# A change to a kernel

A Trainium2 kernel in raw Bass. Each change is traced through the code before it is run; then its result is given, and at the end why.

## The inputs

From the reference program:

~~~python
kernel_name = 'mk_gnn_ffn_d1_gnn_r8_44c1ef'
~~~

The reference program's inputs, by name, type and shape:

~~~text
x: float32 [6250, 256]
src: int32 [100000]
dst: int32 [100000]
edge_attr_64: float32 [100000, 64]
L0_gnn_W: float32 [256, 256]
L0_gnn_A: float32 [1, 576]
L0_ffn_Wr: float32 [256, 8]
L0_ffn_br: float32 [8]
L0_ffn_W1: float32 [8, 256, 256]
L0_ffn_b1: float32 [8, 256]
L0_ffn_g1: float32 [8, 256]
L0_ffn_be1: float32 [8, 256]
L0_ffn_m1: float32 [8, 256]
L0_ffn_v1: float32 [8, 256]
L0_ffn_W2: float32 [8, 256, 256]
L0_ffn_b2: float32 [8, 256]
L0_ffn_g2: float32 [8, 256]
L0_ffn_be2: float32 [8, 256]
L0_ffn_m2: float32 [8, 256]
L0_ffn_v2: float32 [8, 256]
L0_ffn_Wo: float32 [8, 256, 256]
L0_ffn_bo: float32 [8, 256]
~~~

## The kernel

This version passes the check below. Parts that the changes do not touch are left out, as marked.

~~~python
from contextlib import ExitStack
import concourse.bass as bass
from concourse import mybir
F32 = mybir.dt.float32
F32R = mybir.dt.float32r
BF16 = mybir.dt.bfloat16
I32 = mybir.dt.int32
U32 = mybir.dt.uint32
ALU = mybir.AluOpType
ACT = mybir.ActivationFunctionType
AX = mybir.AxisListType
NODES, EDGES, F, EDIM, EXPERTS = 6250, 100000, 256, 64, 8
NB = 125
NB_HALF = (NB + 1) // 2
BLOCKS = NODES // NB
GROUPS = BLOCKS // 2
TILES = 17
CAP = TILES * 128
ROW = F + 2
KC = F // 128
SPAN = 32
ROWS_D = EDGES // SPAN
PS = 125
CB = 5
CHUNKS = BLOCKS // CB
ALPHA, LN_EPS, BN_EPS = 0.2, 1e-5, 1e-3
FAR = 1e30
HI, LO = 0, 1
STAGED = 6
PRODUCTS = ((HI, HI), (HI, LO), (LO, HI))
NT_ROUNDS = [(0, 6), (6, 12), (12, 17)]
STEPS = {
    0: [("edges", 0)],
    1: [("nt0", 0)],
    2: [("scores", 0), ("nt1", 0)],
    3: [("nt2", 0), ("colmax", 0)],
    4: [("nodemax", 0)],
    5: [("spread", 0), ("edges", 1)],
    6: [("weights", 0), ("nt0", 1)],
    7: [("scores", 1), ("nt1", 1)],
    8: [("aggregate", 0), ("nt2", 1), ("colmax", 1)],
    9: [("nodemax", 1), ("turn", 0)],
    10: [("spread", 1), ("project", 0)],
    11: [("weights", 1)],
    13: [("aggregate", 1)],
    14: [("turn", 1)],
    15: [("project", 1)],
    16: [("moments", None)],
    17: [("normalise", None)],
    19: [("turn_x", None)],
    20: [("route", None)],
    21: [("gates", None)],
    22: [("turn_w", None)],
    23: [("base", None)],
}
SLOTS = 24
def layer_order():
    out = []
    for n in range(EXPERTS + 2):
        for layer, e in ((1, n), (2, n - 1), (3, n - 2)):
            if 0 <= e < EXPERTS:
                out.append((layer, e))
    return out
LAYERS = layer_order()
def gnn_ffn_program(nc, x, src, dst, edge_attr, gnn_W, gnn_A, Wr, br, W1, b1, g1, be1, m1, v1,
                    W2, b2, g2, be2, m2, v2, Wo, bo, out):
    table = nc.dram_tensor("table", (NODES, ROW), F32, kind="Internal").ap()
# ... lines 68 to 70 left out
    with ExitStack() as ctx:
        def sb(name, shape, dt=F32):
            return ctx.enter_context(nc.sbuf_tensor(name, shape, dt))
        def sem(name):
            return ctx.enter_context(nc.semaphore(name))
        def pair(name):
            return [sem(f"{name}{q}") for q in range(2)]
        def bank(name, dt=F32):
            return ctx.enter_context(nc.psum_tensor(name, [128, 2048 // (2 if dt == BF16 else 4)], dt))
# ... lines 80 to 89 left out
        ident = sb("ident", [128, 128])
# ... lines 91 to 105 left out
        std = sb("std", [NB, 2, CB])
# ... lines 107 to 121 left out
        XC, TR = 2 * CB * F, 2 * CB * ROW
# ... lines 123 to 125 left out
        t_edge = sb("t_edge", [128, 2, TILES])
        other = sb("other", [128, 2, NB, TILES], BF16)
        masked = sb("masked", [128, NB_HALF, TILES])
        colmax = sb("colmax", [128, NB])
# ... lines 130 to 132 left out
        spread = sb("spread", [128, TILES, 2])
        logit = sb("logit", [128, TILES])
        score = sb("score", [128, TILES])
        ex = sb("ex", [128, TILES])
        wgt = sb("wgt", [128, TILES, NB])
        den = sb("den", [NB, 2])
# ... lines 139 to 144 left out
        xn = sb("xn", [NB, 2, F])
# ... lines 146 to 149 left out
        r_inv = sb("r_inv", [NB, 2])
        r_w = sb("r_w", [NB, 2, EXPERTS])
        r_wT = aggT.rearrange("p c n -> p (c n)")[0:EXPERTS, :]
        gate = sb("gate", [NB, 2, EXPERTS])
        agg = base = xn
        h1 = sb("h1", [128, 2, 2, KC, 2 * NB], F32R)
        h2 = sb("h2", [128, 2, 2, KC, 2 * NB], F32R)
        h_mem = sb("h_mem", [128, 2, 512])
# ... lines 158 to 164 left out
        R = EXPERTS * KC
# ... lines 166 to 170 left out
        SAMPLES = EDGES // PS // SPAN
        HALF = BLOCKS * SAMPLES // 2
# ... lines 173 to 177 left out
        p_agg = bank("p_agg")
        p_nt = [bank("p_nt0", BF16), bank("p_nt1", BF16)]
        p_att = bank("p_att")
        p_mix = bank("p_mix")
# ... lines 182 to 218 left out
        other_ready = pair("other_ready")
        nt_done = sem("nt_done")
        mine_ready = sem("mine_ready")
        colmax_ready = sem("colmax_ready")
        colmax_turned = sem("colmax_turned")
        node_ready = sem("node_ready")
        spread_done = sem("spread_done")
        score_ready = sem("score_ready")
        exp_ready = sem("exp_ready")
        wgt_ready = sem("wgt_ready")
        agg_done = sem("agg_done")
        den_ready = sem("den_ready")
        agg_ready = sem("agg_ready")
        agg_turned = sem("agg_turned")
# ... lines 233 to 248 left out
        base_ready = sem("base_ready")
# ... lines 250 to 257 left out
        l3_done = sem("l3_done")
        y_added = sem("y_added")
        out_stored = sem("out_stored")
        def wait(eng, semaphore, value):
            if not isinstance(value, int) or value > 0:
                eng.wait_ge(semaphore, value)
        def over_groups(eng, attention, experts, last_expert=None):
            def group(i, attend, expert):
                for s in range(SLOTS):
                    if expert:
                        experts(i - 1, *LAYERS[s])
                    if attend:
                        for what, q in STEPS.get(s, []):
                            attention(i, what, q)
                if expert and last_expert:
                    last_expert(i - 1)
            group(0, True, False)
            with eng.Fori(1, GROUPS) as i:
                group(i, True, True)
            group(GROUPS, False, True)
        block = ctx.enter_context(nc.Block())
        @block.sync
        def _(sp):
            sp.dma_start(gw, gnn_W.rearrange("(c p) f -> p c f", p=128)).then_inc(l_gnn, 16)
            sp.dma_start(a_cols[:], gnn_A[0, 0:2 * F].rearrange("(c p) -> p c", p=128), allow_slow_non_contiguous=True).then_inc(l_gnn, 16)
            sp.dma_start(a_e[:], gnn_A[0:1, 2 * F:2 * F + EDIM].broadcast_to([128, EDIM])).then_inc(l_gnn, 16)
            sp.dma_start(xc[:, 0], x_blocks[:, 0:CB, :]).then_inc(l_x[0], 16)
            sp.dma_start(dst_all, dst.rearrange("(p n) -> p n", p=PS)).then_inc(l_dst, 16)
            sp.dma_start(xc[:, 1], x_blocks[:, CB:2 * CB, :]).then_inc(l_x[1], 16)
            for n, a in enumerate((b1, g1, be1, m1, v1, b2, g2, be2, m2, v2)):
                sp.dma_start(bn_in[:, n, :], a.rearrange("e (c p) -> (e c) p", p=128)).then_inc(l_bn, 16)
            sp.dma_start(wr[:], Wr.rearrange("(c p) e -> p c e", p=128)).then_inc(l_small, 16)
            sp.dma_start(br_row[:], br.rearrange("(o e) -> o e", o=1)).then_inc(l_small, 16)
            sp.dma_start(bo_sb[:], bo).then_inc(l_small, 16)
            def store_rows(c, q, last=False):
                sp.wait_ge(table_dots, c + 1)
                sp.dma_start(table_blocks[:, bass.ds(c * CB, CB), :], tr[:, q]).then_inc(table_stored[q], 16)
                if not last:
                    sp.dma_start(xc[:, q], x_blocks[:, bass.ds(c * CB + 2 * CB, CB), :]).then_inc(l_x[q], 16)
            sp.wait_ge(consts_ready, 1)
            with sp.Fori(0, CHUNKS // 2 - 1) as i:
                sp.wait_ge(w_split, i * STAGED)
                for n in range(STAGED):
                    w, k = (W1, W2, Wo)[n % 3], n // 3
                    sp.dma_start(w_staged[:, n], w[bass.ds(i * 2 + k, 1)].rearrange("e (c p) f -> p (e c) f", p=128)).then_inc(l_w, 16)
                for q in range(2):
                    store_rows(i * 2 + q, q)
            for q in range(2):
                store_rows(CHUNKS - 2 + q, q, last=True)
            sp.wait_ge(starts_ready, 1)
            def load_edges(i, q):
                first = sp.value_load(starts[0:1, bass.ds(i * 2 + q, 1)], min_val=0, max_val=EDGES - CAP)
                for t, of in ((src_t, src), (dst_t, dst)):
                    sp.dma_start(t[:, q, :], of[bass.ds(first, CAP)].rearrange("(p j) -> p j", j=TILES)).then_inc(edges_loaded[q], 16)
                sp.dma_start(attr[:, q], edge_attr[bass.ds(first, CAP), :].rearrange("(p j) d -> p j d", j=TILES)).then_inc(edges_loaded[q], 16)
            def load_x(i, q):
                sp.dma_start(x1[:, q, :], x[bass.ds(i * (2 * NB) + q * NB, NB), :]).then_inc(x_loaded[q], 16)
            def store_out(g):
                sp.wait_ge(y_added, g * EXPERTS + EXPERTS + 1)
                sp.dma_start(out[bass.ds(g * (2 * NB), 2 * NB), :].rearrange("(q p) f -> p q f", p=NB), acc[:]).then_inc(out_stored, 16)
            def next_loads(i):
                for q in range(2):
                    sp.wait_ge(gathered[q], i * (16 * TILES))
                    sp.wait_ge(other_ready[q], i)
                    load_edges(i, q)
                for q in range(2):
                    if q == 0:
                        sp.wait_ge(base_ready, i)
                    load_x(i, q)
            for q in range(2):
                load_edges(0, q)
                load_x(0, q)
            next_loads(1)
            with sp.Fori(2, GROUPS) as i:
                next_loads(i)
                store_out(i - 2)
            store_out(GROUPS - 2)
            store_out(GROUPS - 1)
            sp.wait_ge(out_stored, 16 * (GROUPS + 1))
        @block.gpsimd
        def _(pool):
            nc.gpsimd.memset(ones[:], 1.0)
            nc.gpsimd.memset(ident[:], 0.0)
            nc.gpsimd.memset(eps_ln[:], LN_EPS)
            nc.gpsimd.memset(eps_bn[:], BN_EPS)
            nc.gpsimd.memset(two_blocks[:], float(2 * NB))
            for q in range(2):
                nc.gpsimd.memset(block_base[:, q:q + 1], float(NB * q - 2 * NB))
            nc.gpsimd.iota(bound_row_i[:], pattern=[[NB, BLOCKS]], base=0, channel_multiplier=0)
            nc.gpsimd.iota(bound_col_i[:], pattern=[[0, 1]], base=0, channel_multiplier=NB)
            nc.gpsimd.iota(ids_i, pattern=[[1, NB], [0, TILES]], base=0, channel_multiplier=0)
            pool.drain()
            nc.gpsimd.affine_select(out=ident[:], in_=ident[:], compare_op=ALU.not_equal, fill=1.0, base=0,
                                    pattern=[[-1, 128]], channel_multiplier=1)
            nc.gpsimd.tensor_copy(bound_row[:], bound_row_i[:])
            nc.gpsimd.tensor_copy(bound_col[:], bound_col_i[:])
            nc.gpsimd.tensor_copy(node_ids.rearrange("p n j -> p (n j)"), ids_i)
            pool.drain()
            nc.gpsimd.tensor_copy(ident_b[:], ident[:]).then_inc(consts_ready, 1)
            def split_weights(i):
                for n in range(STAGED):
                    pool.wait_ge(l_w, i * (16 * STAGED) + 16 * STAGED)
                    w, k = (w1, w2, wo)[n % 3], n // 3
                    e = bass.ds(i * (2 * KC) + k * KC, KC)
                    nc.gpsimd.tensor_copy(w[:, HI, e], w_staged[:, n]).then_inc(w_hi_ready, 1)
                    pool.wait_ge(w_hi_ready, i * STAGED + n + 1)
                    nc.gpsimd.tensor_tensor(w[:, LO, e], w_staged[:, n], w[:, HI, e].bitcast(F32), ALU.subtract).then_inc(w_split, 1)
            pool.wait_ge(row_ready, 1)
            nc.gpsimd.indirect_dma_start(window, None, dst_rows, bass.IndirectOffsetOnAxis(ap=row_i[:].bitcast(U32), axis=0)).then_inc(window_loaded, 16)
            with pool.Fori(0, EXPERTS // 2) as i:
                split_weights(i)
            pool.wait_ge(w_split, 3 * EXPERTS)
            for q in range(2):
                pool.wait_ge(table_stored[q], 16 * (CHUNKS // 2))
            def gather(i, q):
                wait(pool, other_ready[q], i)
                pool.wait_ge(edges_loaded[q], i * 48 + 48)
                nc.gpsimd.tensor_tensor(block_base[:, q:q + 1], block_base[:, q:q + 1], two_blocks[:], ALU.add)
                wait(pool, agg_done, i * 2 + q - 1)
                nc.gpsimd.tensor_tensor(attr[:, q], attr[:, q], a_e[:].unsqueeze(1).broadcast_to([128, TILES, EDIM]),
                                        ALU.mult).then_inc(products_ready[q], 1)
                for j in range(TILES):
                    nc.gpsimd.indirect_dma_start(
                        rows[:, q, j, :], None, table,
                        bass.IndirectOffsetOnAxis(ap=src_t[:, q, j:j + 1].bitcast(U32), axis=0)).then_inc(gathered[q], 16)
            for q in range(2):
                gather(0, q)
            with pool.Fori(1, GROUPS) as i:
                for q in range(2):
                    gather(i, q)
        @block.scalar
        def _(act):
            act.nop().then_inc(h1_ready, 1)
            act.nop().then_inc(h2_ready, 1)
            act.nop().then_inc(out_stored, 16)
            act.wait_ge(consts_ready, 1)
            act.wait_ge(l_bn, 160)
# ... lines 395 to 397 left out
            def table_chunk(c, q):
                act.wait_ge(stats_ready, c + 1)
                nc.scalar.activation(std[:, q, :], mv[:, q, :, 1], ACT.Sqrt, bias=eps_ln[0:NB, :]).then_inc(std_ready, 1)
                act.wait_ge(rstd_ready, c + 1)
                wait(act, table_stored[q], (c - q) * 8)
                for b in range(CB):
                    last = nc.scalar.activation(tr[:, q, b, 0:F], xc[:, q, b, :], ACT.Identity,
                                                bias=nmr[:, q, b:b + 1], scale=rstd[:, q, b:b + 1])
                last.then_inc(table_rows, 1)
            for q in range(2):
                table_chunk(q, q)
            with act.Fori(1, CHUNKS // 2) as i:
                for q in range(2):
                    table_chunk(i * 2 + q, q)
            def attention(i, what, q):
                b = i * 2 + (q or 0)
                if what in ("nt0", "nt1", "nt2"):
                    r = int(what[2])
                    lo, hi = NT_ROUNDS[r]
                    act.wait_ge(nt_done, b * 3 + r + 1)
                    if r == 0:
                        wait(act, spread_done, b)
                    nc.scalar.activation(mine_T[:, lo:hi, :].rearrange("p j e -> p (j e)"),
                                         p_nt[(r) % 2][0:NB, 0:(hi - lo) * 128], ACT.Copy, bias=1.0, scale=-1.0).then_inc(mine_ready, 1)
                elif what == "weights":
                    act.wait_ge(score_ready, b + 1)
                    wait(act, wgt_ready, b)
                    nc.scalar.activation(ex[:], score[:], ACT.Exp).then_inc(exp_ready, 1)
                elif what == "aggregate":
                    act.wait_ge(den_ready, b + 1)
                    wait(act, agg_turned, b)
                    nc.scalar.activation(agg[:, q, :], p_agg[0:NB, 0:F], ACT.Copy, scale=den[:, 1:2]).then_inc(agg_ready, 1)
                elif what == "turn":
                    act.wait_ge(agg_turned, b + 1)
                    nc.scalar.activation(aggT.rearrange("p c n -> p (c n)"), p_mix[:, 0:KC * NB], ACT.Copy).then_inc(aggT_ready, 1)
                elif what == "moments":
                    act.wait_ge(moments_ready, i + 1)
                    nc.scalar.activation(lnstd[:], lnmv[:, :, 1], ACT.Sqrt, bias=eps_ln[0:NB, :]).then_inc(lnstd_ready, 1)
                elif what == "turn_x":
                    act.wait_ge(x_turned, i + 1)
                    nc.scalar.activation(xT[:, HI].rearrange("p c n -> p (c n)"), p_mix[:, 0:KC * 2 * NB], ACT.Copy).then_inc(xT_hi_ready, 1)
                elif what == "route":
                    act.wait_ge(negmax_ready, i + 1)
                    for z in range(2):
                        last = nc.scalar.activation(r_exp[:, z, :], p_mix[0:NB, z * EXPERTS:(z + 1) * EXPERTS], ACT.Exp,
                                                    bias=r_negmax[:, z:z + 1], accum_out=r_sum[:, z:z + 1])
                    last.then_inc(r_exp_ready, 1)
                elif what == "turn_w":
                    act.wait_ge(w_turned, i + 1)
                    nc.scalar.activation(r_wT, p_mix[0:EXPERTS, 0:2 * NB], ACT.Copy).then_inc(wT_ready, 1)
            def experts(g, layer, e):
                n = g * EXPERTS + e
                if layer == 3:
                    return
                done, bank_, h, full, hi_ready, lo_ready = ((l1_done, p_l1, h1, h1_full, h1_hi_ready, h1_ready),
                                                            (l2_done, p_l2, h2, h2_full, h2_hi_ready, h2_ready))[layer - 1]
                act.wait_ge(lo_ready, n + 1)
                act.wait_ge(done, n + 1)
                for m in range(KC):
                    k = e * KC + m
                    last = nc.scalar.activation(h_full[:, layer - 1, m, :], bank_[:, m * 2 * NB:(m + 1) * 2 * NB], ACT.Relu,
                                                bias=bn_cols[:, 2 * layer - 1, k:k + 1], scale=bn_cols[:, 2 * layer - 2, k:k + 1])
                last.then_inc(full, 1)
                act.wait_ge(full, n + 1)
                nc.scalar.activation(h[:, e % 2, HI], h_full[:, layer - 1], ACT.Copy).then_inc(hi_ready, 1)
            act.wait_ge(bn_cols_ready, 1)
            over_groups(act, attention, experts)
        @block.vector
        def _(v):
            V = nc.vector
            v.nop().then_inc(y_added, 1)
            V.memset(tr[:, :, :, F:F + 1], 1.0)
            v.wait_ge(l_gnn, 48)
            V.tensor_copy(a_wide, a_cols[:].unsqueeze(2).broadcast_to([128, 2 * KC, 128])).then_inc(awide_ready, 1)
            def stats(c, q):
                v.wait_ge(l_x[q], (c - q) * 8 + 16)
                for b in range(CB):
                    V.bn_stats(st6[:, q, b, :], xc[:, q, b, :])
                v.drain()
                for b in range(CB):
                    last = V.bn_aggr(mv[:, q, b, :], st6[:, q, b, :])
                last.then_inc(stats_ready, 1)
            def scale(c, q):
                v.wait_ge(std_ready, c + 1)
                V.reciprocal(rstd[:, q, :], std[:, q, :])
                v.drain()
                V.scalar_tensor_tensor(out=nmr[:, q, :], in0=mv[:, q, :, 0], scalar=-1.0, in1=rstd[:, q, :],
                                       op0=ALU.mult, op1=ALU.mult).then_inc(rstd_ready, 1)
            def dot_rows(c, q):
                v.wait_ge(table_rows, c + 1)
                for b in range(CB):
                    V.tensor_tensor_reduce(junk[:, 0, :], tr[:, q, b, 0:F], u_rows[:, 0, :], 1.0, 0.0, ALU.mult, ALU.add,
                                           dots[:, q, 0, b:b + 1])
                    V.tensor_tensor_reduce(junk[:, 1, :], tr[:, q, b, 0:F], u_rows[:, 1, :], 1.0, 0.0, ALU.mult, ALU.add,
                                           dots[:, q, 1, b:b + 1])
                    v.drain()
                V.tensor_copy(tr[:, q, :, F + 1], dots[:, q, 0, :]).then_inc(table_dots, 1)
                V.tensor_copy(sdst[:, bass.ds(c * CB, CB)], dots[:, q, 1, :])
# ... lines 496 to 500 left out
            v.drain()
            V.tensor_reduce(below_n[:], below, AX.X, ALU.add).then_inc(counts_ready, 1)
            v.wait_ge(gwT_done, 1)
            V.tensor_copy(gwT.rearrange("p c f -> p (c f)"), p_l1[:, :]).then_inc(gw_copied, 1)
# ... lines 505 to 518 left out
            v.drain()
            V.tensor_scalar(start_col[:], start_col[:], float(EDGES - CAP), None, ALU.min).then_inc(start_ready, 1)
            v.wait_ge(bn_var_ready, 1)
            V.reciprocal(bn_tmp, bn_tmp)
# ... lines 523 to 533 left out
            v.wait_ge(bn_turned, 1)
            V.tensor_copy(bn_cols.rearrange("p n k -> p (n k)"), p_l3[:, 0:4 * EXPERTS * KC]).then_inc(bn_cols_ready, 1)
            dot_rows(0, 0)
            with v.Fori(0, CHUNKS // 2 - 1) as i:
# ... lines 538 to 551 left out
            V.tensor_tensor(sdst_r[:], sdst_r[:], sdst3[:, :, 1], ALU.subtract)
            v.drain()
            V.tensor_copy(sdst3[:, :, 2], sdst_r[:])
            def attention(i, what, q):
                b = i * 2 + (q or 0)
                if what == "edges":
                    v.wait_ge(products_ready[q], i + 1)
                    V.tensor_scalar(dst_l[:], dst_t[:, q, :], block_base[:, q:q + 1], None, ALU.subtract)
                    V.tensor_reduce(s_edge[:], attr[:, q], AX.X, ALU.add)
                    v.drain()
                    wait(v, nt_done, (b - 1) * 3)
                    V.tensor_tensor(other[:, q], dst_l[:].unsqueeze(1).broadcast_to([128, NB, TILES]), node_ids[:],
                                    ALU.not_equal).then_inc(other_ready[q], 1)
                elif what == "scores":
                    v.wait_ge(other_ready[q], i + 1)
                    v.wait_ge(gathered[q], i * (16 * TILES) + 16 * TILES)
                    V.tensor_tensor(t_edge[:, q, :], rows[:, q, :, F + 1], s_edge[:], ALU.add)
                    v.drain()
                    for lo, hi in ((0, NB_HALF), (NB_HALF, NB)):
                        V.scalar_tensor_tensor(out=masked[:, 0:hi - lo], in0=other[:, q, lo:hi], scalar=-FAR,
                                               in1=t_edge[:, q, :].unsqueeze(1).broadcast_to([128, hi - lo, TILES]), op0=ALU.mult, op1=ALU.add)
                        v.drain()
                        last = V.tensor_reduce(colmax[:, lo:hi], masked[:, 0:hi - lo], AX.X, ALU.max)
                        if lo == 0:
                            v.drain()
                    last.then_inc(colmax_ready, 1)
                elif what == "nodemax":
                    v.wait_ge(colmax_turned, b + 1)
                    V.tensor_reduce(node_t[:, 0:1], p_att[0:NB, 0:128], AX.X, ALU.max)
                    V.tensor_copy(node6[:, 0:3], sdst3[:, bass.ds(b, 1), :].rearrange("p o k -> p (o k)"))
                    v.drain()
# ... lines 583 to 591 left out
                    V.tensor_copy(node6[:, 4:5], node_t[:, 3:4])
                    v.drain()
                    V.tensor_tensor(node6[:, 5:6], node_t[:, 3:4], node6[:, 4:5], ALU.subtract).then_inc(node_ready, 1)
                elif what == "spread":
                    v.wait_ge(spread_done, b + 1)
                    V.tensor_reduce(spread[:], p_att[:, 128:128 + 6 * TILES].rearrange("p (j v k) -> p j v k", v=2, k=3),
                                    AX.X, ALU.add)
                    v.drain()
                    V.tensor_tensor(logit[:], t_edge[:, q, :], spread[:, :, 0], ALU.add)
# ... lines 601 to 604 left out
                    v.drain()
                    V.tensor_scalar(score[:], logit[:], 0.0, None, ALU.min).then_inc(score_ready, 1)
                elif what == "weights":
                    v.wait_ge(exp_ready, b + 1)
                    wait(v, agg_done, b)
                    V.scalar_tensor_tensor(out=wgt[:], in0=other[:, q].rearrange("p n j -> p j n"), scalar=0.0,
                                           in1=ex[:].unsqueeze(2).broadcast_to([128, TILES, NB]),
                                           op0=ALU.is_equal, op1=ALU.mult).then_inc(wgt_ready, 1)
                elif what == "aggregate":
                    v.wait_ge(agg_done, b + 1)
                    V.tensor_scalar(den[:, 0:1], p_agg[0:NB, F:F + 1], 1e-30, None, ALU.max)
                    v.drain()
                    V.reciprocal(den[:, 1:2], den[:, 0:1]).then_inc(den_ready, 1)
                elif what == "project":
                    v.wait_ge(projected, b + 1)
                    v.wait_ge(x_loaded[q], i * 16 + 16)
                    V.tensor_tensor(x1[:, q, :], p_mix[0:NB, F:2 * F], x1[:, q, :], ALU.add).then_inc(x1_ready, 1)
                elif what == "moments":
                    v.drain()
                    for z in range(2):
# ... lines 625 to 629 left out
                elif what == "normalise":
                    v.wait_ge(lnstd_ready, i + 1)
                    wait(v, x_turned, i)
                    V.reciprocal(lnr[:], lnstd[:])
                    v.drain()
                    for z in range(2):
                        last = V.tensor_scalar(xn[:, z, :], x1[:, z, :], lnmv[:, z, 0:1], lnr[:, z:z + 1], ALU.subtract, ALU.mult)
                    last.then_inc(xn_ready, 1)
                elif what == "turn_x":
                    v.wait_ge(xT_hi_ready, i + 1)
                    V.tensor_tensor(xT[:, LO].rearrange("p c n -> p (c n)"), p_mix[:, 0:KC * 2 * NB],
                                    xT[:, HI].rearrange("p c n -> p (c n)").bitcast(F32), ALU.subtract).then_inc(xT_ready, 1)
                elif what == "route":
                    v.wait_ge(routed, i + 1)
                    V.tensor_reduce(r_negmax[:], p_mix[0:NB, 0:2 * EXPERTS].rearrange("p (q e) -> p q e", q=2), AX.X, ALU.max,
                                    negate=True).then_inc(negmax_ready, 1)
                elif what == "gates":
                    v.wait_ge(r_exp_ready, i + 1)
                    V.reciprocal(r_inv[:], r_sum[:])
# ... lines 649 to 651 left out
                    last.then_inc(r_w_ready, 1)
                elif what == "base":
                    v.wait_ge(bias_done, i + 1)
                    V.tensor_tensor(base[:], p_mix[0:NB, :].rearrange("p (q f) -> p q f", q=2), x1[:], ALU.add).then_inc(base_ready, 1)
            def add_layer(g, layer, e):
                n = g * EXPERTS + e
                if layer < 3:
                    h, hi_ready, ready = ((h1, h1_hi_ready, h1_ready), (h2, h2_hi_ready, h2_ready))[layer - 1]
                    v.wait_ge(hi_ready, n + 1)
                    V.tensor_tensor(h[:, e % 2, LO], h_full[:, layer - 1], h[:, e % 2, HI].bitcast(F32), ALU.subtract).then_inc(ready, 1)
                    return
                if e == 0:
                    V.tensor_copy(gate[:], r_w[:])
                    v.drain()
                    v.wait_ge(out_stored, g * 16 + 16)
                v.wait_ge(l3_done, n + 1)
                for z in range(2):
                    last = V.scalar_tensor_tensor(out=acc[:, z, :], in0=p_l3[0:NB, z * F:(z + 1) * F], scalar=gate[:, z, e:e + 1],
                                                  in1=(base if e == 0 else acc)[:, z, :], op0=ALU.mult, op1=ALU.add)
                last.then_inc(y_added, 1)
            def experts(g, layer, e):
                s = LAYERS.index((layer, e))
                if s > 0:
                    add_layer(g, *LAYERS[s - 1])
            def last_expert(g):
                add_layer(g, *LAYERS[-1])
            over_groups(v, attention, experts, last_expert)
        @block.tensor
        def _(pe):
            T = nc.tensor
# ... lines 682 to 694 left out
            pe.wait_ge(counts_ready, 1)
            T.matmul(p_att[0:BLOCKS, 0:1], below_n[:], ones[0:PS, 0:1], start=True, stop=True).then_inc(counts_summed, 1)
            pe.wait_ge(start_ready, 1)
            T.matmul(p_att[0:1, 64:64 + BLOCKS], start_col[:], ident[0:BLOCKS, 0:BLOCKS], start=True, stop=True).then_inc(start_turned, 1)
            pe.wait_ge(bn_rows_ready, 1)
            for n in range(4):
# ... lines 701 to 704 left out
            pe.wait_ge(bn_cols_ready, 1)
            pe.wait_ge(l_small, 48)
            def attention(i, what, q):
                b = i * 2 + (q or 0)
                if what in ("nt0", "nt1", "nt2"):
                    r = int(what[2])
                    lo, hi = NT_ROUNDS[r]
                    if r == 0:
                        pe.wait_ge(other_ready[q], i + 1)
                        wait(pe, mine_ready, b * 3)
                    if r == 2:
                        pe.wait_ge(mine_ready, b * 3 + 1)
# ... lines 717 to 719 left out
                elif what == "colmax":
                    pe.wait_ge(colmax_ready, b + 1)
                    wait(pe, score_ready, b)
                    T.transpose(p_att[0:NB, 0:128], colmax[:], ident[:]).then_inc(colmax_turned, 1)
                elif what == "spread":
                    pe.wait_ge(mine_ready, b * 3 + 3)
                    pe.wait_ge(node_ready, b + 1)
                    for j in range(TILES):
                        last = T.matmul(p_att[:, 128 + 6 * j:134 + 6 * j], mine_T[:, j, :], node6[:], start=True, stop=True)
                    last.then_inc(spread_done, 1)
                elif what == "aggregate":
                    pe.wait_ge(wgt_ready, b + 1)
                    wait(pe, agg_ready, b)
                    for j in range(TILES):
                        last = T.matmul(p_agg[0:NB, 0:F + 1], wgt[:, j, :], rows[:, q, j, 0:F + 1], start=(j == 0), stop=(j == TILES - 1))
                    last.then_inc(agg_done, 1)
                elif what == "turn":
                    pe.wait_ge(agg_ready, b + 1)
                    if q == 0:
                        wait(pe, base_ready, i)
                    else:
                        pe.wait_ge(x1_ready, b)
                    for c in range(KC):
                        last = T.transpose(p_mix[:, c * NB:(c + 1) * NB], agg[:, q, c * 128:(c + 1) * 128], ident[0:NB, 0:NB])
                    last.then_inc(agg_turned, 1)
                elif what == "project":
                    pe.wait_ge(aggT_ready, b + 1)
                    for c in range(KC):
# ... lines 748 to 767 left out
                elif what == "turn_w":
                    pe.wait_ge(r_w_ready, i + 1)
                    for z in range(2):
                        last = T.transpose(p_mix[0:EXPERTS, z * NB:(z + 1) * NB], r_w[:, z, :], ident[0:NB, 0:NB])
                    last.then_inc(w_turned, 1)
                elif what == "base":
                    pe.wait_ge(wT_ready, i + 1)
                    for z in range(2):
                        last = T.matmul(p_mix[0:NB, z * F:(z + 1) * F], r_wT[:, z * NB:(z + 1) * NB], bo_sb[:], start=True, stop=True)
                    last.then_inc(bias_done, 1)
            def experts(g, layer, e):
                n = g * EXPERTS + e
                if layer == 1:
                    if e == 0:
                        pe.wait_ge(xT_ready, g + 1)
                        pe.wait_ge(w_split, 3 * EXPERTS)
                    pe.wait_ge(h1_ready, n + 1)
                    for m in range(KC):
                        for c in range(KC):
                            for a, b in PRODUCTS:
                                last = T.matmul(p_l1[:, m * 2 * NB:(m + 1) * 2 * NB], w1[:, a, e * KC + c, m * 128:(m + 1) * 128], xT[:, b, c, :],
                                                start=(c == 0 and (a, b) == PRODUCTS[0]), stop=(c == KC - 1 and (a, b) == PRODUCTS[-1]))
                    last.then_inc(l1_done, 1)
                elif layer == 2:
                    pe.wait_ge(h2_ready, n + 1)
                    pe.wait_ge(h1_ready, n + 2)
                    for m in range(KC):
                        for c in range(KC):
                            for a, b in PRODUCTS:
                                last = T.matmul(p_l2[:, m * 2 * NB:(m + 1) * 2 * NB], w2[:, a, e * KC + c, m * 128:(m + 1) * 128], h1[:, e % 2, b, c, :],
                                                start=(c == 0 and (a, b) == PRODUCTS[0]), stop=(c == KC - 1 and (a, b) == PRODUCTS[-1]))
                    last.then_inc(l2_done, 1)
                else:
                    pe.wait_ge(y_added, n + 1)
                    pe.wait_ge(h2_ready, n + 2)
                    for z in range(2):
                        for c in range(KC):
                            for a, b in PRODUCTS:
                                last = T.matmul(p_l3[0:NB, z * F:(z + 1) * F], h2[:, e % 2, a, c, z * NB:(z + 1) * NB], wo[:, b, e * KC + c, :],
                                                start=(c == 0 and (a, b) == PRODUCTS[0]), stop=(c == KC - 1 and (a, b) == PRODUCTS[-1]))
                    last.then_inc(l3_done, 1)
            over_groups(pe, attention, experts)
_INS = ['x', 'src', 'dst', 'edge_attr_64', 'L0_gnn_W', 'L0_gnn_A', 'L0_ffn_Wr', 'L0_ffn_br', 'L0_ffn_W1', 'L0_ffn_b1',
        'L0_ffn_g1', 'L0_ffn_be1', 'L0_ffn_m1', 'L0_ffn_v1', 'L0_ffn_W2', 'L0_ffn_b2', 'L0_ffn_g2', 'L0_ffn_be2',
        'L0_ffn_m2', 'L0_ffn_v2', 'L0_ffn_Wo', 'L0_ffn_bo']
def kernel(**inputs):
# ... lines 814 to 818 left out
    for name in _INS:
        a = _np.ascontiguousarray(inputs[name])
        arrays[f"in_{name}_dram"] = a
        args.append(nc.dram_tensor(f"in_{name}_dram", a.shape, mybir.dt.from_np(a.dtype), kind="ExternalInput").ap())
    out = nc.dram_tensor("out_dram", (NODES, F), F32, kind="ExternalOutput").ap()
# ... lines 824 to 827 left out
~~~

## The check

Each version is built for the chip and then run in the instruction-level simulator with its race detector on. The run must end, and the outputs must be finite and agree with the reference within bounds. A version can fail by a data race, a semaphore race, a deadlock, NaN or inf, wrong values, a read of memory that it has not written, or a refusal by the build. The simulator fills memory that was never written with NaN and refuses most reads of bytes that still belong to an earlier tile. The race detector takes semaphore waits and drains, with what follows from them, as order. Queue order serves between TensorE's matmuls and transposes, except in the row-tile case below; on another engine it does not order a compute instruction's write after an earlier compute instruction's read, whatever the distance. It also counts as data races, when nothing orders them, two engines on one PSUM bank and 32-partition quadrant, reads included; two matmuls from different row tiles of one tiling mode into one bank and quadrant; and two Pool instructions in which different Q7 cores both read or both write the same 16 partitions, the cores being counted from each operand's start partition. A wait on an engine's compute instruction covers its earlier compute instructions. Most reads of SBUF or PSUM bytes last written under another tensor's name are refused, padding included.

## Change 1, to the kernel above

~~~diff
--- before.py
+++ after.py
@@ -29,39 +29,31 @@
 STAGED = 6
 PRODUCTS = ((HI, HI), (HI, LO), (LO, HI))
 NT_ROUNDS = [(0, 6), (6, 12), (12, 17)]
-STEPS = {
-    0: [("edges", 0)],
-    1: [("nt0", 0)],
-    2: [("scores", 0), ("nt1", 0)],
-    3: [("nt2", 0), ("colmax", 0)],
-    4: [("nodemax", 0)],
-    5: [("spread", 0), ("edges", 1)],
-    6: [("weights", 0), ("nt0", 1)],
-    7: [("scores", 1), ("nt1", 1)],
-    8: [("aggregate", 0), ("nt2", 1), ("colmax", 1)],
-    9: [("nodemax", 1), ("turn", 0)],
-    10: [("spread", 1), ("project", 0)],
-    11: [("weights", 1)],
-    13: [("aggregate", 1)],
-    14: [("turn", 1)],
-    15: [("project", 1)],
-    16: [("moments", None)],
-    17: [("normalise", None)],
-    19: [("turn_x", None)],
-    20: [("route", None)],
-    21: [("gates", None)],
-    22: [("turn_w", None)],
-    23: [("base", None)],
+SLOTS = 24
+FRAMES = 3
+BLOCK_STEPS = {
+    "edges": 0, "nt0": 1, "scores0": 1, "nt1": 1, "nt2": 2, "scores1": 2, "colmax": 4, "nodemax": 5, "spread": 6,
+    "score": 7, "exp": 7, "weights": 8, "aggregate0": 10, "aggregate1": 11, "aggregate2": 12, "den": 13, "scale": 13,
+    "turn": 14, "turned": 14, "project": 15, "residual": 16,
 }
-SLOTS = 24
-def layer_order():
-    out = []
-    for n in range(EXPERTS + 2):
-        for layer, e in ((1, n), (2, n - 1), (3, n - 2)):
-            if 0 <= e < EXPERTS:
-                out.append((layer, e))
-    return out
-LAYERS = layer_order()
+GROUP_STEPS = {
+    "moments": 28, "std": 28, "normalise": 29, "turn_x": 30, "x_hi": 30, "x_lo": 31, "route": 32, "route_max": 33,
+    "route_exp": 33, "gates": 34, "turn_w": 35, "turned_w": 35, "bias": 36, "base": 37,
+}
+AGG_PARTS = [(0, 6), (6, 12), (12, 17)]
+FIRST_LAYER = {1: 32, 2: 36, 3: 40}
+def timetable():
+    steps, layers = {}, {}
+    for name, slot in BLOCK_STEPS.items():
+        for q in range(2):
+            steps.setdefault(slot + q * (SLOTS // 2), []).append((name, q))
+    for name, slot in GROUP_STEPS.items():
+        steps.setdefault(slot, []).append((name, 0))
+    for layer, slot in FIRST_LAYER.items():
+        for e in range(EXPERTS):
+            layers[slot + 3 * e] = (layer, e)
+    return steps, layers
+STEPS, LAYERS = timetable()
 def gnn_ffn_program(nc, x, src, dst, edge_attr, gnn_W, gnn_A, Wr, br, W1, b1, g1, be1, m1, v1,
                     W2, b2, g2, be2, m2, v2, Wo, bo, out):
     table = nc.dram_tensor("table", (NODES, ROW), F32, kind="Internal").ap()
@@ -151,7 +143,8 @@
         r_w = sb("r_w", [NB, 2, EXPERTS])
         r_wT = aggT.rearrange("p c n -> p (c n)")[0:EXPERTS, :]
         gate = sb("gate", [NB, 2, EXPERTS])
-        agg = base = xn
+        base = xn
+        agg = wgt.rearrange("p j n -> p (j n)")[0:NB, 0:F]
         h1 = sb("h1", [128, 2, 2, KC, 2 * NB], F32R)
         h2 = sb("h2", [128, 2, 2, KC, 2 * NB], F32R)
         h_mem = sb("h_mem", [128, 2, 512])
@@ -219,6 +212,7 @@
         other_ready = pair("other_ready")
         nt_done = sem("nt_done")
         mine_ready = sem("mine_ready")
+        half_ready = sem("half_ready")
         colmax_ready = sem("colmax_ready")
         colmax_turned = sem("colmax_turned")
         node_ready = sem("node_ready")
@@ -261,20 +255,21 @@
         def wait(eng, semaphore, value):
             if not isinstance(value, int) or value > 0:
                 eng.wait_ge(semaphore, value)
-        def over_groups(eng, attention, experts, last_expert=None):
-            def group(i, attend, expert):
+        def over_groups(eng, attention, experts, behind=0):
+            def frame(i, ages):
                 for s in range(SLOTS):
-                    if expert:
-                        experts(i - 1, *LAYERS[s])
-                    if attend:
-                        for what, q in STEPS.get(s, []):
-                            attention(i, what, q)
-                if expert and last_expert:
-                    last_expert(i - 1)
-            group(0, True, False)
-            with eng.Fori(1, GROUPS) as i:
-                group(i, True, True)
-            group(GROUPS, False, True)
+                    for age in ages:
+                        if s + age * SLOTS - behind in LAYERS:
+                            experts(i - age, *LAYERS[s + age * SLOTS - behind])
+                    for age in ages:
+                        for what, q in STEPS.get(s + age * SLOTS, []):
+                            attention(i - age, what, q)
+            frame(0, (0,))
+            frame(1, (1, 0))
+            with eng.Fori(FRAMES - 1, GROUPS) as i:
+                frame(i, (2, 1, 0))
+            frame(GROUPS, (2, 1))
+            frame(GROUPS + 1, (2,))
         block = ctx.enter_context(nc.Block())
         @block.sync
         def _(sp):
@@ -315,24 +310,28 @@
             def store_out(g):
                 sp.wait_ge(y_added, g * EXPERTS + EXPERTS + 1)
                 sp.dma_start(out[bass.ds(g * (2 * NB), 2 * NB), :].rearrange("(q p) f -> p q f", p=NB), acc[:]).then_inc(out_stored, 16)
-            def next_loads(i):
+            def next_edges(i):
                 for q in range(2):
                     sp.wait_ge(gathered[q], i * (16 * TILES))
                     sp.wait_ge(other_ready[q], i)
                     load_edges(i, q)
+            def next_x(i):
+                sp.wait_ge(base_ready, i)
                 for q in range(2):
-                    if q == 0:
-                        sp.wait_ge(base_ready, i)
                     load_x(i, q)
             for q in range(2):
                 load_edges(0, q)
                 load_x(0, q)
-            next_loads(1)
-            with sp.Fori(2, GROUPS) as i:
-                next_loads(i)
+            next_edges(1)
+            next_edges(2)
+            next_x(1)
+            with sp.Fori(2, GROUPS - 1) as i:
+                next_edges(i + 1)
+                next_x(i)
                 store_out(i - 2)
-            store_out(GROUPS - 2)
-            store_out(GROUPS - 1)
+            next_x(GROUPS - 1)
+            for g in range(GROUPS - 3, GROUPS):
+                store_out(g)
             sp.wait_ge(out_stored, 16 * (GROUPS + 1))
         @block.gpsimd
         def _(pool):
@@ -410,7 +409,7 @@
                 for q in range(2):
                     table_chunk(i * 2 + q, q)
             def attention(i, what, q):
-                b = i * 2 + (q or 0)
+                b = i * 2 + q
                 if what in ("nt0", "nt1", "nt2"):
                     r = int(what[2])
                     lo, hi = NT_ROUNDS[r]
@@ -419,30 +418,30 @@
                         wait(act, spread_done, b)
                     nc.scalar.activation(mine_T[:, lo:hi, :].rearrange("p j e -> p (j e)"),
                                          p_nt[(r) % 2][0:NB, 0:(hi - lo) * 128], ACT.Copy, bias=1.0, scale=-1.0).then_inc(mine_ready, 1)
-                elif what == "weights":
+                elif what == "exp":
                     act.wait_ge(score_ready, b + 1)
                     wait(act, wgt_ready, b)
                     nc.scalar.activation(ex[:], score[:], ACT.Exp).then_inc(exp_ready, 1)
-                elif what == "aggregate":
+                elif what == "scale":
                     act.wait_ge(den_ready, b + 1)
                     wait(act, agg_turned, b)
-                    nc.scalar.activation(agg[:, q, :], p_agg[0:NB, 0:F], ACT.Copy, scale=den[:, 1:2]).then_inc(agg_ready, 1)
-                elif what == "turn":
+                    nc.scalar.activation(agg, p_agg[0:NB, 0:F], ACT.Copy, scale=den[:, 1:2]).then_inc(agg_ready, 1)
+                elif what == "turned":
                     act.wait_ge(agg_turned, b + 1)
                     nc.scalar.activation(aggT.rearrange("p c n -> p (c n)"), p_mix[:, 0:KC * NB], ACT.Copy).then_inc(aggT_ready, 1)
-                elif what == "moments":
+                elif what == "std":
                     act.wait_ge(moments_ready, i + 1)
                     nc.scalar.activation(lnstd[:], lnmv[:, :, 1], ACT.Sqrt, bias=eps_ln[0:NB, :]).then_inc(lnstd_ready, 1)
-                elif what == "turn_x":
+                elif what == "x_hi":
                     act.wait_ge(x_turned, i + 1)
                     nc.scalar.activation(xT[:, HI].rearrange("p c n -> p (c n)"), p_mix[:, 0:KC * 2 * NB], ACT.Copy).then_inc(xT_hi_ready, 1)
-                elif what == "route":
+                elif what == "route_exp":
                     act.wait_ge(negmax_ready, i + 1)
                     for z in range(2):
                         last = nc.scalar.activation(r_exp[:, z, :], p_mix[0:NB, z * EXPERTS:(z + 1) * EXPERTS], ACT.Exp,
                                                     bias=r_negmax[:, z:z + 1], accum_out=r_sum[:, z:z + 1])
                     last.then_inc(r_exp_ready, 1)
-                elif what == "turn_w":
+                elif what == "turned_w":
                     act.wait_ge(w_turned, i + 1)
                     nc.scalar.activation(r_wT, p_mix[0:EXPERTS, 0:2 * NB], ACT.Copy).then_inc(wT_ready, 1)
             def experts(g, layer, e):
@@ -552,8 +551,13 @@
             V.tensor_tensor(sdst_r[:], sdst_r[:], sdst3[:, :, 1], ALU.subtract)
             v.drain()
             V.tensor_copy(sdst3[:, :, 2], sdst_r[:])
+            def greatest(q, lo, hi):
+                V.scalar_tensor_tensor(out=masked[:, 0:hi - lo], in0=other[:, q, lo:hi], scalar=-FAR,
+                                       in1=t_edge[:, q, :].unsqueeze(1).broadcast_to([128, hi - lo, TILES]), op0=ALU.mult, op1=ALU.add)
+                v.drain()
+                return V.tensor_reduce(colmax[:, lo:hi], masked[:, 0:hi - lo], AX.X, ALU.max)
             def attention(i, what, q):
-                b = i * 2 + (q or 0)
+                b = i * 2 + q
                 if what == "edges":
                     v.wait_ge(products_ready[q], i + 1)
                     V.tensor_scalar(dst_l[:], dst_t[:, q, :], block_base[:, q:q + 1], None, ALU.subtract)
@@ -562,19 +566,15 @@
                     wait(v, nt_done, (b - 1) * 3)
                     V.tensor_tensor(other[:, q], dst_l[:].unsqueeze(1).broadcast_to([128, NB, TILES]), node_ids[:],
                                     ALU.not_equal).then_inc(other_ready[q], 1)
-                elif what == "scores":
+                elif what == "scores0":
                     v.wait_ge(other_ready[q], i + 1)
                     v.wait_ge(gathered[q], i * (16 * TILES) + 16 * TILES)
                     V.tensor_tensor(t_edge[:, q, :], rows[:, q, :, F + 1], s_edge[:], ALU.add)
                     v.drain()
-                    for lo, hi in ((0, NB_HALF), (NB_HALF, NB)):
-                        V.scalar_tensor_tensor(out=masked[:, 0:hi - lo], in0=other[:, q, lo:hi], scalar=-FAR,
-                                               in1=t_edge[:, q, :].unsqueeze(1).broadcast_to([128, hi - lo, TILES]), op0=ALU.mult, op1=ALU.add)
-                        v.drain()
-                        last = V.tensor_reduce(colmax[:, lo:hi], masked[:, 0:hi - lo], AX.X, ALU.max)
-                        if lo == 0:
-                            v.drain()
-                    last.then_inc(colmax_ready, 1)
+                    greatest(q, 0, NB_HALF).then_inc(half_ready, 1)
+                elif what == "scores1":
+                    v.wait_ge(half_ready, b + 1)
+                    greatest(q, NB_HALF, NB).then_inc(colmax_ready, 1)
                 elif what == "nodemax":
                     v.wait_ge(colmax_turned, b + 1)
                     V.tensor_reduce(node_t[:, 0:1], p_att[0:NB, 0:128], AX.X, ALU.max)
@@ -592,7 +592,7 @@
                     V.tensor_copy(node6[:, 4:5], node_t[:, 3:4])
                     v.drain()
                     V.tensor_tensor(node6[:, 5:6], node_t[:, 3:4], node6[:, 4:5], ALU.subtract).then_inc(node_ready, 1)
-                elif what == "spread":
+                elif what == "score":
                     v.wait_ge(spread_done, b + 1)
                     V.tensor_reduce(spread[:], p_att[:, 128:128 + 6 * TILES].rearrange("p (j v k) -> p j v k", v=2, k=3),
                                     AX.X, ALU.add)
@@ -610,12 +610,12 @@
                     V.scalar_tensor_tensor(out=wgt[:], in0=other[:, q].rearrange("p n j -> p j n"), scalar=0.0,
                                            in1=ex[:].unsqueeze(2).broadcast_to([128, TILES, NB]),
                                            op0=ALU.is_equal, op1=ALU.mult).then_inc(wgt_ready, 1)
-                elif what == "aggregate":
+                elif what == "den":
                     v.wait_ge(agg_done, b + 1)
                     V.tensor_scalar(den[:, 0:1], p_agg[0:NB, F:F + 1], 1e-30, None, ALU.max)
                     v.drain()
                     V.reciprocal(den[:, 1:2], den[:, 0:1]).then_inc(den_ready, 1)
-                elif what == "project":
+                elif what == "residual":
                     v.wait_ge(projected, b + 1)
                     v.wait_ge(x_loaded[q], i * 16 + 16)
                     V.tensor_tensor(x1[:, q, :], p_mix[0:NB, F:2 * F], x1[:, q, :], ALU.add).then_inc(x1_ready, 1)
@@ -635,11 +635,11 @@
                     for z in range(2):
                         last = V.tensor_scalar(xn[:, z, :], x1[:, z, :], lnmv[:, z, 0:1], lnr[:, z:z + 1], ALU.subtract, ALU.mult)
                     last.then_inc(xn_ready, 1)
-                elif what == "turn_x":
+                elif what == "x_lo":
                     v.wait_ge(xT_hi_ready, i + 1)
                     V.tensor_tensor(xT[:, LO].rearrange("p c n -> p (c n)"), p_mix[:, 0:KC * 2 * NB],
                                     xT[:, HI].rearrange("p c n -> p (c n)").bitcast(F32), ALU.subtract).then_inc(xT_ready, 1)
-                elif what == "route":
+                elif what == "route_max":
                     v.wait_ge(routed, i + 1)
                     V.tensor_reduce(r_negmax[:], p_mix[0:NB, 0:2 * EXPERTS].rearrange("p (q e) -> p q e", q=2), AX.X, ALU.max,
                                     negate=True).then_inc(negmax_ready, 1)
@@ -653,7 +653,7 @@
                 elif what == "base":
                     v.wait_ge(bias_done, i + 1)
                     V.tensor_tensor(base[:], p_mix[0:NB, :].rearrange("p (q f) -> p q f", q=2), x1[:], ALU.add).then_inc(base_ready, 1)
-            def add_layer(g, layer, e):
+            def experts(g, layer, e):
                 n = g * EXPERTS + e
                 if layer < 3:
                     h, hi_ready, ready = ((h1, h1_hi_ready, h1_ready), (h2, h2_hi_ready, h2_ready))[layer - 1]
@@ -669,13 +669,7 @@
                     last = V.scalar_tensor_tensor(out=acc[:, z, :], in0=p_l3[0:NB, z * F:(z + 1) * F], scalar=gate[:, z, e:e + 1],
                                                   in1=(base if e == 0 else acc)[:, z, :], op0=ALU.mult, op1=ALU.add)
                 last.then_inc(y_added, 1)
-            def experts(g, layer, e):
-                s = LAYERS.index((layer, e))
-                if s > 0:
-                    add_layer(g, *LAYERS[s - 1])
-            def last_expert(g):
-                add_layer(g, *LAYERS[-1])
-            over_groups(v, attention, experts, last_expert)
+            over_groups(v, attention, experts, behind=1)
         @block.tensor
         def _(pe):
             T = nc.tensor
@@ -705,7 +699,7 @@
             pe.wait_ge(bn_cols_ready, 1)
             pe.wait_ge(l_small, 48)
             def attention(i, what, q):
-                b = i * 2 + (q or 0)
+                b = i * 2 + q
                 if what in ("nt0", "nt1", "nt2"):
                     r = int(what[2])
                     lo, hi = NT_ROUNDS[r]
@@ -727,12 +721,13 @@
                     for j in range(TILES):
                         last = T.matmul(p_att[:, 128 + 6 * j:134 + 6 * j], mine_T[:, j, :], node6[:], start=True, stop=True)
                     last.then_inc(spread_done, 1)
-                elif what == "aggregate":
-                    pe.wait_ge(wgt_ready, b + 1)
-                    wait(pe, agg_ready, b)
-                    for j in range(TILES):
+                elif what.startswith("aggregate"):
+                    if what == "aggregate0":
+                        pe.wait_ge(wgt_ready, b + 1)
+                    for j in range(*AGG_PARTS[int(what[-1])]):
                         last = T.matmul(p_agg[0:NB, 0:F + 1], wgt[:, j, :], rows[:, q, j, 0:F + 1], start=(j == 0), stop=(j == TILES - 1))
-                    last.then_inc(agg_done, 1)
+                    if what == "aggregate2":
+                        last.then_inc(agg_done, 1)
                 elif what == "turn":
                     pe.wait_ge(agg_ready, b + 1)
                     if q == 0:
@@ -740,7 +735,7 @@
                     else:
                         pe.wait_ge(x1_ready, b)
                     for c in range(KC):
-                        last = T.transpose(p_mix[:, c * NB:(c + 1) * NB], agg[:, q, c * 128:(c + 1) * 128], ident[0:NB, 0:NB])
+                        last = T.transpose(p_mix[:, c * NB:(c + 1) * NB], agg[:, c * 128:(c + 1) * 128], ident[0:NB, 0:NB])
                     last.then_inc(agg_turned, 1)
                 elif what == "project":
                     pe.wait_ge(aggT_ready, b + 1)
@@ -770,7 +765,7 @@
                     for z in range(2):
                         last = T.transpose(p_mix[0:EXPERTS, z * NB:(z + 1) * NB], r_w[:, z, :], ident[0:NB, 0:NB])
                     last.then_inc(w_turned, 1)
-                elif what == "base":
+                elif what == "bias":
                     pe.wait_ge(wT_ready, i + 1)
                     for z in range(2):
                         last = T.matmul(p_mix[0:NB, z * F:(z + 1) * F], r_wT[:, z * NB:(z + 1) * NB], bo_sb[:], start=True, stop=True)
~~~

### Trace

1. Hunks in order.
- STEPS and LAYERS come from `timetable()`. Block steps sit at slot + 12q, group steps at 28–37, layers at 32/36/40 + 3e.
- `agg` becomes a view of `wgt`; `base` stays on `xn`.
- `half_ready` is added.
- `over_groups` now runs frames of ages (0), (1,0), a loop of (2,1,0), (2,1), (2), with `behind`.
- The sync loads split into `next_edges` and `next_x`.
- Scalar steps are renamed.
- Vector: `scores` is halved, steps are renamed, and experts run with `behind=1` in place of `last_expert`.
- Tensor: the aggregate is in three parts without `wait(pe, agg_ready, b)`, and `turn` reads `agg[:, c*128...]`.
- Lines inside nt, project, turn_x, route, gates and moments are left out.

2. Timetable. Layer 1 takes 32,35..53, layer 2 36..57, layer 3 40..61. Residues mod 3 are 2, 0, 1, so no key collides. The next group is 24 later, and 53 to 56 keeps the spacing. Vector's last layer lands at 62, which is frame g+2, slot 14. Frame 26 (GROUPS+1, age 2) covers group 24, so every group finishes.

3. Does `agg` over `wgt` clash? The view has 256 of 2125 floats on 125 partitions, under the same tensor. Scalar `scale` of b waits `den_ready`, which follows `agg_done` b+1, so the matmuls have read `wgt`. Vector `weights` of b+1 comes at slot 20 after b's start; `residual` of b at slot 16 already waited `projected` b+1. Project waits `aggT_ready`, after `agg_turned`. The transposes have therefore read `agg`; this closes.

4. The removed wait on `agg_ready`: aggregate0 of b+1 (slot 22) overwrites `p_agg`, which `scale` of b (13) reads. Tensor `turn` of b (14) holds `pe.wait_ge(agg_ready, b + 1)` ahead of it in the same queue. `den` of b was read before `den_ready`. Closed by that wait. `den` of b+1 waits `agg_done`, hence also follows the scalar's read of `den`.

5. `p_mix` within a frame: turn q1 2, project 3, residual 4, turn_x 6, x_lo 7, route 8, max/exp 9, turn_w 11, bias 12, base 13, turn q0 14, project 15, residual 16. Turn q0 waits `base_ready` i; turn q1 waits `x1_ready` b. The order is consistent with these waits. `r_wT` on `aggT`: turned_w waits `w_turned`, after project in the tensor queue; turned q0 waits `agg_turned`, after bias.

6. Loads. `next_edges(2)` waits `other_ready` 2, raised in frame 1 slots 0 and 12. Group 0's x is already loaded. `next_x(1)` waits `base_ready` 1, frame 1 slot 13, before residual (1,0) at slot 16. In the loop, `next_edges(i+1)` needs slot 12 of frame i and `next_x(i)` slot 13, then `store_out(i-2)` needs slot 14. Layer (3,0) of i-1 wants `out_stored` at slot 17. No cycle appears. Group GROUPS-1's edges are loaded at i=23, and the three trailing stores match 25 groups.

7. Score halves. The second write of `masked` follows the first reduce through `half_ready` b+1. `colmax` is rewritten only after nodemax waited `colmax_turned`. `t_edge` and `other` are per q and reused 24 slots later, with drains between for Vector's own accesses, and `other` also behind Vector's wait on `nt_done` for the tensor reads. `ex` is protected by `wgt_ready` b.

8. Expert buffers. `h1[e%2]` is rewritten after `l1_done` of e (32+3e); layer 2 of e-2 issued at 30+3e on the tensor queue, so it is covered. For `h2`, layer 3 of e-2 is at 34+3e against 36+3e. `xT` HI is rewritten at 54 after `x_turned`, following layer 1 e7 at 53. `acc` goes through `y_added`, then `l3_done`.

9. `gate` is single. Layer 3 e7 of g reads `scalar=gate[:, z, e:e + 1]` at frame g+2, slot 14. `V.tensor_copy(gate[:], r_w[:])` for g+1 runs in frame g+2, slot 17 (key 40). Queue order on Vector does not order that write after the read. What lies between? In the loop frames, age 0 supplies `scores1` of q1 at slot 14, after the experts, and `greatest` holds `v.drain()`. Those frames are ordered.

10. Frame GROUPS = 25 has ages (2, 1) and no age 0. Vector there:
- slot 14: (3,7) of group 23 (key 61); age 1 key 37 is no layer, and STEPS[38] is empty.
- slot 15: key 38, (1,2) of group 24: wait `h1_hi_ready`, one subtract.
- slot 16: key 39, (2,1): wait `h2_hi_ready`, one subtract.
- slot 17: key 40, (3,0): the copy into `gate`, with its drain after the copy.
Steps 39, 40 and 41 are empty too. No drain separates the read from the write.

11. Could the two waits carry the order? Take n = 192+e.
- (1,2): `h1_hi_ready` comes from Scalar after `h1_ready` 195 and `l1_done`. Count 195 includes the opening nop and is reached by Vector's (1,1), at key 35, slot 12, before (3,7).
- (2,1): Scalar waits `h2_ready` 194, met by Vector's (2,0) at slot 13. Tensor (2,1) waits `h2_ready` 194 and `h1_ready` n+2 = 195, again (1,1).
- Tensor's earlier (3,7) waits `y_added` 192, which with the nop means e6 of group 23, not e7. Tensor (3,0), which waits for e7, comes after (2,1).
- `store_out(23)` waits for e7's `y_added`, but Vector waits `out_stored` only after the copy and its drain.
So nothing Vector waited on before the copy follows (3,7).

12. Did the old order have it? There (3,7) ended a group and then (1,0), (1,1) ran; `h1_hi_ready` for (1,1) needed tensor's wait on `h1_ready` from (1,0), issued after (3,7). That chain ordered the copy. The new interleave removed it.

13. Weighing. The aliased `agg`, the dropped `agg_ready` wait, the loads and the halves close. The open pair is Vector's read of `gate[:, z, 7:8]` by (3,7) of group 23 and the write of all `gate` for group 24 in frame 25. It involves the same partitions and bytes on one engine, with neither drain nor covering wait. It does not depend on the left-out lines, since none lies between them. Values would probably be right, as the scalar is read well before; the race detector should report it. The forecast is a data race late in the run.

Verdict before the run: it fails with a data race (chance of passing: 13 in 100).

### Result

The version failed with a data race.

~~~text
RaceCondition: Single-core race (core 0)
WRITE(gate) without proper synchronization with prior op READ(gate) which is DVE instruction #2737, but this WRITE is only synchronized with DVE instructions through #2735.
Prior Instruction I-2045 : DVE TensorScalarPtr wait:S[l3_done]>=192 out=[dt.float32@acc_set:[[512, 125], [1, 256]]] in=[dt.float32@p_l3_set:[[512, 125], [1, 256]], dt.float32@gate_set+7:[[16, 125], [1, 1]], dt.float32@acc_set:[[512, 125], [1, 256]]] op0=AluOpType.mult reverse0=False op1=AluOpType.add reverse1=False apply_transpose=False is_tensor_scalar_addr=False is_scalar_tensor_tensor=True is_tensor_tensor_scan=False negate_second_output=False 
Current Instruction I-2051 : DVE TensorCopy out=[dt.float32@gate_set:[[16, 125], [1, 16]]] in=[dt.float32@r_w_set:[[16, 125], [1, 16]]] 
  Fil
~~~

## Trying a fix

Steps 9 to 11 found this fault. The prior read, DVE #2737 under `l3_done>=192`, is expert 7 of group 23; I-2051, covered only through #2735, is group 24's `gate` copy. The repair needs Vector completion before that copy, in every frame shape.

~~~diff
--- before.py
+++ after.py
@@ -662,4 +662,5 @@
                     return
                 if e == 0:
+                    v.drain()
                     V.tensor_copy(gate[:], r_w[:])
                     v.drain()
~~~

The new drain stands between the last gate read of one group and the copy for the next, so the copy is ordered even in the frame without age 0. It adds no semaphore count, memory or cyclic wait. After it only group 24's expert layers remain; their `h1`, `h2`, `acc` and PSUM reuse follows existing waits. A hidden fault in that tail or wrong values at the end are the remaining risks, and both look small. Chance of passing: 91 in 100.

The patched version passed the check.

The patched version passed, so the drain closes the race and no later one shows; it was not run on a chip. It cures the fault for the check. The drain stands before every group's `gate` copy, though frame 25 is where one was missing, and it makes Vector's two preceding subtracts complete too. Moving `v.wait_ge(out_stored, g * 16 + 16)` ahead of the copy would, by the code, give the same order without a drain. No hunk of the change is proven alone.

## Why change 1 failed

The deciding rule is the stated check: outside TensorE, queue order does not order a compute instruction's write after an earlier compute instruction's read. Before the change, (3,7) preceded (1,0) and (1,1), and Vector's wait for (1,1)'s `h1_hi_ready` passed through the `h1_ready` that (1,0) raised after the read.

A chip is likely unharmed (not run): the Trainium skill's page "PSUM — Partial Sum Buffer" calls the VectorE queue a strict FIFO, and in it the copy stands behind the read with two subtracts between them.

On a chip. Only the checker objects to this; by the code and the pages no harm to the result on a chip follows (not run).

The trace in hindsight. The forecast was right, and steps 9 to 11 decided it; the recount agrees with their slots and counts. Step 12 named the old protection correctly. The increment of `projected`, used in step 3, is in left-out lines, so step 3's argument for the closing of `agg` over `wgt` rests partly on them. The last `weights` write (frame 24, slot 20) stands before the `gate` copy in Vector's queue; the failing run reported none of these writes, and the patched version passed with them unchanged. The trace named no second fault, and none showed.

To carry over. When a static schedule overlaps more groups, trace each single buffer's last read against the next group's write in the epilogue frames too, where the steps whose drains gave the order in the loop are missing. On any engine but TensorE, check whether a drain, or a wait that reaches past the read, stands in between.
